# A change to a kernel

A Trainium2 kernel in raw Bass. Each change is traced through the code before it is run; then its result is given, and at the end why.

## The inputs

The reference program's inputs, by name, type and shape:

~~~text
x: float32 [16, 512, 128]
adj: float32 [512, 512]
L0_gnn_Wg0: float32 [128, 128]
L0_gnn_bg0: float32 [128]
L0_gnn_Wg1: float32 [128, 128]
L0_gnn_bg1: float32 [128]
L0_gnn_Wih: float32 [4, 512, 128]
L0_gnn_Whh: float32 [4, 512, 128]
L0_gnn_bih: float32 [4, 512]
L0_gnn_bhh: float32 [4, 512]
L1_gnn_alpha_train: float32 [512]
L1_gnn_w: float32 [128, 128]
L1_gnn_d: float32 [128]
L1_gnn_fc_in_w: float32 [128, 128]
L1_gnn_fc_in_b: float32 [128]
L2_gnn_W1: float32 [128, 128]
L2_gnn_b1: float32 [128]
L2_gnn_W2: float32 [128, 128]
L2_gnn_b2: float32 [128]
L3_gnn_W_lin: float32 [128, 128]
L3_gnn_W_val: float32 [128, 128]
L3_gnn_a: float32 [4, 32]
L3_gnn_W_out: float32 [128, 128]
L3_gnn_src: int32 [256]
L3_gnn_dst: int32 [256]
~~~

## The kernel

This version passes the check below. Parts that the changes do not touch are left out, as marked.

~~~python
from contextlib import ExitStack
import concourse.bass as bass
from concourse import mybir
F32 = mybir.dt.float32
I32 = mybir.dt.int32
ALU = mybir.AluOpType
ACT = mybir.ActivationFunctionType
AX = mybir.AxisListType
ds = bass.ds
P = 128
N = 512
C = N // P
# ... lines 13 to 17 left out
    def __init__(self, eng, sem, lag=0):
        self.eng, self.sem, self.lag, self.n = eng, sem, lag, 0
# ... lines 20 to 27 left out
    def wait(self, back=0):
# ... lines 29 to 40 left out
def take(eng, sem, n=1):
    eng.wait_ge(sem, n)
    eng.sem_inc(sem, -n)
def allocators(nc, ctx):
    def sb(name, shape, dt=F32):
        return ctx.enter_context(nc.sbuf_tensor(name, shape, dt))
    def ps(name, shape, dt=F32):
        return ctx.enter_context(nc.psum_tensor(name, shape, dt))
    def sem(name):
        return ctx.enter_context(nc.semaphore(name))
    return sb, ps, sem
def laplacian(nc, k, adj, x, ins):
    with ExitStack() as ctx:
        sb, ps, sem = allocators(nc, ctx)
        sums = sb("sums", [P, 8, C])
        dsel = sb("dsel", [P, C, P])
        dinv_row = ps("dinv_row", [P, N])
        turned = ps("turned", [P, 2, N])
# ... lines 59 to 70 left out
        def _(sp):
# ... lines 72 to 92 left out
            get(k.alpha[:], "L1_gnn_alpha_train", lambda w: w.rearrange("(o n) -> o n", o=1).broadcast_to([P, N]))
            for i, name in enumerate(("L3_gnn_src", "L3_gnn_dst")):
                get(k.edge_row[:, i, :], name, lambda w: w.rearrange("(o e) -> o e", o=1).broadcast_to([P, E]))
# ... lines 96 to 125 left out
        def _(dve):
            link = Link(dve, dve_link)
            rows, cols, diag, good, deg, root, inv, tmp = (sums[:, i, :] for i in range(8))
            dve.wait_ge(adj_loaded, 16)
            dve.wait_ge(consts, 3)
            link(dve.tensor_reduce(rows, k.adj[:], AX.X, ALU.add))
            for c in range(C):
                link(dve.tensor_tensor(dsel[:, c, :], k.adj[:, c, c * P:(c + 1) * P], k.ident[:], ALU.mult))
            link(dve.tensor_reduce(diag, dsel[:], AX.X, ALU.add))
# ... lines 135 to 138 left out
            link(dve.tensor_reduce(cols, k.adj_t[:], AX.X, ALU.add))
            link(dve.tensor_tensor(deg, rows, cols, ALU.add))
            link(dve.tensor_tensor(deg, deg, diag, ALU.subtract))
            link(dve.tensor_scalar(good, deg, 0.0, None, ALU.is_gt))
            link(dve.tensor_tensor(deg, deg, good, ALU.mult))
            link(dve.tensor_tensor(deg, deg, good, ALU.subtract))
            dve.tensor_scalar(deg, deg, 1.0, None, ALU.add).then_inc(deg_ready, 1)
            dve.wait_ge(root_ready, 1)
            link(dve.reciprocal(inv, root))
            link(dve.tensor_tensor(inv, inv, deg, ALU.mult))
            link(dve.tensor_tensor(root, root, inv, ALU.add))
            link(dve.tensor_scalar(root, root, 0.5, None, ALU.mult))
            link(dve.reciprocal(inv, root))
# ... lines 152 to 165 left out
NB = 32
DELTA = 2.0 ** -50
def tridiagonal(nc, k):
    with ExitStack() as ctx:
        sb, ps, sem = allocators(nc, ctx)
        BF16 = mybir.dt.bfloat16
        F16 = mybir.dt.float16
        PARTS = 3
# ... lines 174 to 177 left out
        scale = sb("scale", [P, 2], I32)
        largest = sb("largest", [P, 2])
        below = sb("below", [P, C, N])
        first = sb("first", [P, C, N])
        vwv = sb("vwv", [P, C, NB + 3, 4])
# ... lines 183 to 196 stand in the diff
        x_scaled = sb("x_scaled", [P, C])
        y_scaled = sb("y_scaled", [P, C])
        side = sb("side", [P, C])
        pp_sum = sb("pp_sum", [P, 2])
        sc = sb("sc", [P, 8])
        root = sb("root", [P, 1])
        tiny = sb("tiny", [P, 1])
        off_panel = sb("off_panel", [P, NB])
        tau_panel = sb("tau_panel", [P, NB])
        vw_t = sb("vw_t", [P, N])
        wv_t = sb("wv_t", [P, N])
# ... lines 208 to 214 stand in the diff
        opened = sem("panel_opened")
        norm_ready = sem("norm_ready2")
        coef_ready = sem("coef_ready")
        row_ready = sem("row_ready2")
        product_ready = sem("product_ready")
        dot_ready = sem("dot_ready")
        root_ready = sem("root_ready2")
        e_ready = sem("e_ready")
# ... lines 223 to 225 left out
        turned_ready = sem("turned_ready")
        sides_ready = sem("sides_ready")
        change_ready = sem("change_ready")
        cast_ready = sem("cast_ready")
        panel_kept = sem("panel_kept")
# ... lines 231 to 250 stand in the diff
            def mark(ins, *name):
                did[0] += 1
                ins.then_inc(dve_did, 1)
                pos[name] = did[0]
            def after(*name):
                dve.wait_ge(dve_did, pos[name])
            def after_all():
# ... lines 258 to 264 stand in the diff
            dve.wait_ge(largest_ready, 1)
            mark(dve.tensor_scalar(scale[:, 0:1], largest[:, 1:2].bitcast(I32), 0x7F800000, None, ALU.bitwise_and), "scale")
            after("scale")
            mark(dve.tensor_scalar(scale[:, 1:2], scale[:, 0:1], float(14 << 23), float(240 << 23), ALU.max, ALU.min), "scale")
            after("scale")
            mark(dve.tensor_scalar(scale[:, 0:1], scale[:, 1:2], -1.0, float(268 << 23), ALU.mult, ALU.add), "scale")
            after("scale")
            mark(dve.tensor_scalar(scale[:, 1:2], scale[:, 0:1], -1.0, float(254 << 23), ALU.mult, ALU.add), "scale")
            mark(dve.tensor_scalar(A[:], k.neg[:], scale[:, 0:1].bitcast(F32), -1.0, ALU.mult, ALU.mult), "A")
            after("clear")
            mark(dve.tensor_copy(vwv[:, :, 0, 2], first[:, :, 0]), "e", 0)
            after("A")
            mark(dve.tensor_tensor(y_scaled[:], A[:, :, 0], below[:, :, 0], ALU.mult), "x masked")
            after("x masked")
            mark(dve.scalar_tensor_tensor(out=vwv[:, :, 0, 1], in0=vwv[:, :, 0, 2], scalar=DELTA, in1=y_scaled[:],
                                          op0=ALU.mult, op1=ALU.add), "x", 0)
# ... lines 281 to 293 stand in the diff
            dve.nop().then_inc(opened, 1)
            def split(p, c0):
                if c0 == C - 1:
                    return
                o = c0 * P
                n_casts = sum(C - pc0 for pp, _, _, pc0 in panels if pp < p and pc0 < C - 1)
                for i, r in enumerate(range(c0, C)):
                    dve.wait_ge(cast_ready, n_casts + i + 1)
                    mark(dve.tensor_tensor(parts[:, 1, r, o:N], A[:, r, o:N], parts[:, 0, r, o:N], ALU.subtract), "split", p)
            rows_made = [0]
            def step(j, row, c0, last):
                n = C - c0
                here, there = j % 2, 1 - j % 2
                new = min(j, 2)
                x, e = vwv[:, c0:C, here, 1], vwv[:, c0:C, here, 2]
                x_next, e_next = vwv[:, c0:C, there, 1], vwv[:, c0:C, there, 2]
# ... lines 310 to 316 stand in the diff
                                             vwv[:, c0:C, 2 + first_pair:2 + first_pair + count, 0:2],
                                             by.rearrange("p (j t) -> p j t", t=2).unsqueeze(1).broadcast_to([P, n, count, 2]),
                                             ALU.mult)
# ... lines 320 to 379 stand in the diff
                    rows_made[0] += 1
                    dve.wait_ge(row_ready, rows_made[0])
                    mark(scaled(prod_e[:, c0:C, 1:1 + 2 * (j - 1)], 0, j - 1, row_e[:, 0:2 * (j - 1)]), "prod_e", row + 1)
                after("whole", row)
                mark(dve.scalar_tensor_tensor(out=y_scaled[:, c0:C], in0=whole, scalar=inv_nb, in1=mask, op0=ALU.mult,
                                              op1=ALU.mult), "y_scaled")
                if not last:
                    dve.wait_ge(column_ready, row + 2)
                    if j >= 2:
                        after("prod_e", row + 1)
# ... lines 390 to 395 stand in the diff
                dve.wait_ge(scaled_ready, row + 1)
# ... lines 397 to 410 stand in the diff
                                              op1=ALU.subtract), "w", row)
                if not last:
                    after("w", row)
                    x_on_pairs = on_pairs[:, c0:C, 0:2 * j + 2] if n > 1 else on_pairs_sum[:, 0:2 * j + 2].unsqueeze(1)
                    mark(dve.tensor_tensor(x_on_pairs.rearrange("p c (j t) -> p c j t", t=2), vwv[:, c0:C, 2:3 + j, 1:3],
                                           x_next.unsqueeze(2).unsqueeze(3).broadcast_to([P, n, j + 1, 2]), ALU.mult),
                         "on_pairs", row + 1)
                if n > 1 and not last:
                    after("on_pairs", row + 1)
                    mark(dve.tensor_reduce(on_pairs_sum[:, 0:2 * j + 2], on_pairs[:, c0:C, 0:2 * j + 2].rearrange("p c f -> p f c"),
                                           AX.X, ALU.add), "on_pairs", row + 1)
            changed = 0
            for p, base, steps, c0 in panels:
# ... lines 424 to 430 left out
                dve.tensor_copy(vw_t[0:4 * steps, o:N], change[0:4 * steps, 0, o:N]).then_inc(sides_ready, 1)
# ... lines 432 to 434 left out
                dve.sem_clear(dve_did)
                did[0] = 0
                dve.nop().then_inc(opened, 1)
                for r in range(c0, C):
                    changed += 1
                    dve.wait_ge(change_ready, changed)
                    mark(dve.tensor_tensor(A[:, r, o:N], A[:, r, o:N], change[:, r, o:N], ALU.add), "changed", p + 1, r)
                if p + 1 < len(panels):
                    split(p + 1, panels[p + 1][3])
            after_all()
            for c in range(C):
                mark(dve.tensor_tensor(first[:, c, 0:P], A[:, c, c * P:(c + 1) * P], k.ident[:], ALU.mult), "diag")
            after("diag")
            mark(dve.tensor_scalar(first[:, 0, P:2 * P], k.ident[:], A[:, C - 1, N - 2:N - 1], None, ALU.mult), "last")
            after("last")
            dve.nop().then_inc(set_up, 1)
            dve.wait_ge(set_up, 7)
            dve.wait_ge(panel_kept, len(panels))
            back = scale[:, 1:2].bitcast(F32)
            mark(dve.tensor_copy(k.off[:, N - 2:N - 1], change[:, 1, P - 1:P]), "off")
            mark(dve.tensor_scalar(k.diag[:], change[:, 0, :], back, None, ALU.mult), "diag")
            after("off")
# ... lines 457 to 459 left out
        def _(pool):
            link = Link(pool, pool_link)
            link(pool.memset(below[:], 1.0))
            link(pool.affine_select(out=first[:], in_=below[:], compare_op=ALU.is_equal, fill=0.0, base=-1,
# ... lines 464 to 466 left out
            for t, value in ((k.refl, 0.0), (k.tau, 0.0), (k.off, 0.0), (tiny, TINY * 1e-6)):
# ... lines 468 to 470 left out
            for p, base, steps, c0 in panels:
                n = C - c0
                pool.wait_ge(opened, p + 1)
                link(pool.memset(x_rest[:], 0.0))
                for j in range(steps):
                    row = base + j
                    here, there = j % 2, 1 - j % 2
                    x, x_next = vwv[:, c0:C, here, 1], vwv[:, c0:C, there, 1]
                    nb, whole = off_panel[:, j:j + 1], (y[:, c0:C] if n > 1 else corr_ae[:, 0, c0:C])
                    pool.wait_ge(dve_did, pos["inv_nb", row])
                    link(pool.tensor_scalar(x_scaled[:, c0:C], x, tau, inv_nb, ALU.mult, ALU.mult))
                    pool.tensor_tensor(x_scaled[:, c0:C], x_scaled[:, c0:C], below[:, c0:C, row + 1], ALU.mult)\
                        .then_inc(scaled_ready, 1)
                    pool.wait_ge(dve_did, pos["ae", row])
                    link(pool.tensor_tensor(side[:, c0:C], corr_ae[:, 1, c0:C], nb.broadcast_to([P, n]), ALU.mult))
# ... lines 486 to 492 stand in the diff
                            .then_inc(parts_ready, 1)
        @block.tensor
# ... lines 495 to 501 stand in the diff
                    last = pe.matmul(norm_of(n), vwv[:, c, j % 2, 1:2].broadcast_to([P, P]), vwv[:, c, j % 2, 1:3],
                                     start=(c == c0), stop=(c == C - 1))
                last.then_inc(norm_ready, 1)
            def coefs(row, j):
                pe.wait_ge(newest_ready, row - row // NB)
                pe.wait_ge(dve_did, pos["on_pairs", row])
                used = 2 * j + 2 * min(j, 2)
                pe.matmul(coef[:, 0:used], k.ones[:], on_pairs_sum[:, 0:used], start=True, stop=True).then_inc(coef_ready, 1)
            def row_of(row, count):
                c = (row + 1) // P
                pe.matmul(row_e[:, 0:2 * count].rearrange("p (j t) -> p j t", t=2), first[:, c, row:row + 1].broadcast_to([P, P]),
                          vwv[:, c, 2:2 + count, 1:3], start=True, stop=True).then_inc(row_ready, 1)
            def products(c0, rows):
                for r in rows:
                    for c in range(c0, C):
                        for i in range(HALVES):
                            last = pe.matmul(product[:, r, 0:PARTS], parts[:, i, c, r * P:(r + 1) * P], x_parts[:, c, :],
# ... lines 519 to 522 left out
            for p, base, steps, c0 in panels:
                n = C - c0
                for j in range(steps):
                    row = base + j
                    x_slot = j % 2
                    if row:
                        pe.wait_ge(e_ready, row)
                        pe.wait_ge(vt_ready, row)
                    if 2 <= j < steps - 1:
                        if j > 2:
# ... lines 533 to 539 stand in the diff
                    if n > 1:
                        if row:
                            pe.wait_ge(parts_ready, row)
                        middle = c0 + (1 if n > 2 else 0)
                        if n > 2:
# ... lines 545 to 547 left out
                        products(c0, range(middle, C)).then_inc(product_ready, 1)
                    else:
                        if j:
                            coefs(row, j)
                        pe.matmul(product[:, c0, 0:1], A[:, c0, c0 * P:N], vwv[:, c0, x_slot, 1:2],
                                  start=True, stop=True).then_inc(product_ready, 1)
                    if n > 1:
                        pe.wait_ge(dve_did, pos["pp", row])
                        pe.matmul(totals[:, 0:2], k.ones[:], pp_sum[:], start=True, stop=True).then_inc(dot_ready, 1)
                    else:
                        pe.wait_ge(dve_did, pos["pp", row])
                        pe.matmul(totals[:, 0:2], v[:, c0:C].broadcast_to([P, P]), corr_ae[:, :, c0], start=True, stop=True)\
# ... lines 560 to 562 left out
                pe.wait_ge(dve_did, pos["w", base + steps - 1])
                for i in range(2):
                    for c in range(c0, C):
                        last = pe.transpose(change[0:4 * steps, i, c * P:(c + 1) * P], window(c, i, steps), k.ident[:])
                last.then_inc(turned_ready, 1)
                pe.wait_ge(sides_ready, 2 * (p + 1))
                for r in range(c0, C):
                    pe.matmul(change[:, r, o:N], vw_t[0:4 * steps, r * P:(r + 1) * P], wv_t[0:4 * steps, o:N],
# ... lines 571 to 573 left out
            for c in range(C):
                pe.matmul(change[:, 0, c * P:(c + 1) * P], k.ones[:], first[:, c, 0:P], start=True, stop=True)
            pe.matmul(change[:, 1, 0:P], k.ones[:], first[:, 0, P:2 * P], start=True, stop=True).then_inc(set_up, 1)
        @block.scalar
        def _(act):
            def casts(p, c0, where):
# ... lines 580 to 582 left out
                for r in range(c0, C):
                    if p:
                        act.wait_ge(dve_did, pos["changed", p, r])
                    act.copy(parts[:, 0, r, o:N], A[:, r, o:N]).then_inc(cast_ready, 1)
            act.wait_ge(set_up, 5)
            act.wait_ge(opened, 1)
            for p, base, steps, c0 in panels:
                n = C - c0
                casts(p, c0, None)
                for j in range(steps):
                    row = base + j
                    if j == 0:
                        if n == 1:
                            act.wait_ge(dve_did, pos["changed", p, C - 1])
                        act.copy(prod_e[:, c0:C, 0], A[:, c0:C, row + 1]).then_inc(column_ready, 1)
                    act.wait_ge(norm_ready, row + 1)
                    act.activation(root[:], norm_of(n)[:, 0:1], ACT.Sqrt, bias=tiny[:]).then_inc(root_ready, 1)
                    act.copy(vwv[:, c0:C, 1 - j % 2, 2], first[:, c0:C, row + 1]).then_inc(e_ready, 1)
                    act.wait_ge(dve_did, pos["tau", row])
                    act.activation(vwv[:, c0:C, 2 + j, 0:3:2], v[:, c0:C].unsqueeze(2).broadcast_to([P, n, 2]), ACT.Copy,
                                   scale=tau).then_inc(vt_ready, 1)
                    act.wait_ge(vt_ready, row + 1)
                    act.activation(vt_half[:, c0:C], vwv[:, c0:C, 2 + j, 0], ACT.Copy, scale=0.5).then_inc(half_ready, 1)
# ... lines 606 to 614 stand in the diff
                        act.activation(on_pairs_sum[:, 2 * j + 2:2 * j + 2 + 2 * new].rearrange("p (j t) -> p j t", t=2),
                                       vwv[:, c, 3 + j - new:3 + j, 1:3], ACT.Copy, scale=first[:, c, row + 1:row + 2])\
                            .then_inc(newest_ready, 1)
                act.wait_ge(turned_ready, p + 1)
                act.copy(wv_t[0:4 * steps, c0 * P:N], change[0:4 * steps, 1, c0 * P:N]).then_inc(sides_ready, 1)
                act.activation(k.off[:, base:base + steps], off_panel[:, 0:steps], ACT.Copy, scale=-1.0)
                act.copy(k.tau[:, base:base + steps], tau_panel[:, 0:steps])
                act.copy(k.refl[:, c0:C, base:base + steps], vwv[:, c0:C, 2:2 + steps, 0])
# ... lines 623 to 629 left out
class Unit:
    def __init__(self, n, s, nb, nw, first, slot, t, gate0):
        self.n, self.s, self.nb, self.nw, self.first, self.slot, self.t, self.gate0 = n, s, nb, nw, first, slot, t, gate0
        self.size = nb * nw
        self.gates = [g for g in range(4) if t or g != 1]
        self.last = t == s - 1
def recurrent_units():
    units, gate = [], 0
    for s, nb in ((1, 1), (2, 2), (3, 2), (4, 4)):
        for i in range(B // nb // 2):
            for t in range(s):
                for slot in range(2):
                    u = Unit(len(units), s, nb, N // s, (2 * i + slot) * nb, slot, t, gate)
# ... lines 643 to 645 left out
def eigenvalues_and_recurrence(nc, k):
# ... lines 647 to 652 left out
    with ExitStack() as ctx:
        sb, ps, sem = allocators(nc, ctx)
# ... lines 655 to 673 left out
        whole = sb("whole", [P, 1])
# ... lines 675 to 692 left out
        total = ps("total", [P, N])
        both = ps("both_signs", [P, 2, N])
        lanes = ps("lanes", [P, N])
        ring = ps("gate_ps", [P, 4, N])
# ... lines 697 to 733 left out
        def windows(u):
            return k.h[:, u.first:u.first + u.nb, u.t:u.t + u.s * (u.nw - 1) + 1:u.s]
        def written(u):
            before = [v.n for v in units if v.s == u.s - 1 and v.last and v.first < u.first + u.nb and u.first < v.first + v.nb]
            return max(before) + 1
        @block.tensor
        def _(pe):
# ... lines 741 to 806 left out
            def recurrence():
                for u in units:
                    w = (u.s - 1) * 4
                    for p, g in enumerate(u.gates):
# ... lines 811 to 813 left out
                        elif p == 0:
# ... lines 815 to 868 left out
        def _(act):
            act.nop().then_inc(poly_free, 2)
            def weights():
                for j, to in enumerate((wih_t, whh_t)):
                    for s in range(4):
                        act.wait_ge(turned, j * 4 + s + 1)
                        act.copy(to[:, s * 4:s * 4 + 4, :], ring[:, s, :].rearrange("p (g r) -> p g r", r=P)).then_inc(unturned, 1)
                        yield 1
                act.wait_ge(turned, 9)
                act.copy(k.sq_t[:], ring[:, 0, :].rearrange("p (i m) -> p i m", m=P)).then_inc(unturned, 1)
                yield 1
                act.wait_ge(turned, 10)
                act.copy(k.cols[:], ring[:, 1, 0:36]).then_inc(unturned, 1)
# ... lines 882 to 885 left out
                act.copy(conv_bias[:], ring[:, 3, 0:D]).then_inc(bias_ready, 1)
                act.copy(rowsum[:], ring[0:1, 2, :]).then_inc(bias_ready, 1)
                yield 1
            def convolution():
                for i in range(B + 3):
                    if i < B:
# ... lines 892 to 894 left out
                        act.copy(spread[:, i % 2, :], ring[:, 0, :]).then_inc(conv_done[0], 1)
# ... lines 896 to 904 left out
                    if 0 <= b < B:
# ... lines 906 to 908 left out
                        act.copy(mixed[:, b % 2, :], ring[:, 2, :]).then_inc(conv_done[2], 1)
# ... lines 910 to 952 left out
        def _(pool):
# ... lines 954 to 957 left out
            for b in range(B):
                pool.wait_ge(conv_done[2], b + 1)
                here = mixed[:, b % 2, :].rearrange("p (c d) -> p c d", d=D)
                pool.tensor_tensor(here, here, conv_bias[:].unsqueeze(1).broadcast_to([P, C, D]), ALU.add).then_inc(mixed_ready, 1)
# ... lines 962 to 985 left out
        def _(dve):
# ... lines 987 to 999 left out
            link(dve.tensor_reduce(bound[:], span[:], AX.X, ALU.max))
# ... lines 1001 to 1008 left out
            link(dve.tensor_scalar(whole[:], k.node[:, 0:1], float(L), None, ALU.mult))
            link(dve.tensor_scalar(number[:], k.iota[:, 1:L + 1], whole[:], None, ALU.add))
# ... lines 1011 to 1015 left out
            def sweep():
# ... lines 1017 to 1019 left out
                for i in range(H // BLOCK // 4):
                    for turn in range(4):
                        b = turn % 2
                        for s in range(BLOCK):
                            row = i * (4 * BLOCK) + (turn * BLOCK + s)
                            last = s == BLOCK - 1
                            for way in range(2):
                                pair(dve.scalar_tensor_tensor(out=term[:, way, :], in0=flat, scalar=rows[:, way, row:row + 1],
                                                              in1=poly[:, b, way, s + 1, :], op0=ALU.subtract, op1=ALU.mult))
# ... lines 1029 to 1092 left out
def diffusion_terms(nc, k):
    dt = 1.0 / STEPS
    from math import comb
    with ExitStack() as ctx:
        sb, ps, sem = allocators(nc, ctx)
# ... lines 1098 to 1104 left out
        S, q, M = k.S, k.M, k.M
        bank = ps("diff_ps", [P, 8, N])
# ... lines 1107 to 1148 left out
        def _(act):
            act.activation(half[:], k.alpha[:], ACT.Sigmoid).then_inc(sig, 1)
# ... lines 1151 to 1163 left out
def vectors_and_diffusion(nc, k):
    with ExitStack() as ctx:
        sb, ps, sem = allocators(nc, ctx)
# ... lines 1167 to 1172 left out
        bank = ps("horner_ps", [P, 8, N])
# ... lines 1174 to 1181 left out
        root = sb("vroot", [P, C])
# ... lines 1183 to 1185 left out
        norm_ready = sem("norm_ready")
# ... lines 1187 to 1223 left out
        def _(pe):
            for n, step in enumerate(ORDER):
                kind, i = step[0], step[1]
                here = bank[:, n % 8, :]
                first = max(n - 7, needed(step) + 1)
                if first > 0:
                    pe.wait_ge(free, first)
# ... lines 1231 to 1246 left out
                elif kind == "bias":
                    for nt in range(C):
                        there = here[:, nt * D:(nt + 1) * D]
# ... lines 1250 to 1256 left out
                else:
                    q, g, nt = step
                    def ahead(c):
# ... lines 1260 to 1262 left out
                    if g < 2:
                        pe.wait_ge(free, max(first, place[q, g + 1, 0] + 1))
# ... lines 1265 to 1278 left out
        def _(act):
            for n, step in enumerate(ORDER):
                kind, i = step[0], step[1]
                here = bank[:, n % 8, :]
                if step == (B // 4 - 1, 1, 0):
                    act.wait_ge(norm_ready, 1)
                    act.activation(root[:], norm[:], ACT.Sqrt).then_inc(root_ready, 1)
# ... lines 1286 to 1299 left out
                act.copy(to, here).then_inc(free, 1)
        @block.vector
        def _(dve):
# ... lines 1303 to 1358 left out
            dve.tensor_reduce(norm[:], gam[:], AX.X, ALU.add).then_inc(norm_ready, 1)
# ... lines 1360 to 1363 left out
            tol, se, ae = one[:, 2:3], one[:, 3:4], one[:, 4:5]
# ... lines 1365 to 1412 left out
def back_transform(nc, k):
    LEVELS = 7
    with ExitStack() as ctx:
        sb, ps, sem = allocators(nc, ctx)
# ... lines 1417 to 1443 left out
        def _(pe):
            turn = [0]
            def mine(last):
                turn[0] += 1
                last.then_inc(pe_done, 1)
                pe.wait_ge(dve_done, turn[0])
# ... lines 1450 to 1488 left out
        def _(dve):
            turn = [0]
            def theirs():
                turn[0] += 1
                dve.wait_ge(pe_done, turn[0])
# ... lines 1494 to 1540 left out
def add_turned(nc, k):
    with ExitStack() as ctx:
        _, ps, sem = allocators(nc, ctx)
        bank = ps("turn_back", [P, 4, N])
# ... lines 1545 to 1562 left out
def layer_norm(nc, k, tag, out=None):
    R = C * B
    with ExitStack() as ctx:
        sb, _, sem = allocators(nc, ctx)
        mean = sb("mean" + tag, [P, R])
        var = sb("var" + tag, [P, R])
        root = sb("root" + tag, [P, R])
# ... lines 1570 to 1578 left out
        def _(act):
# ... lines 1580 to 1583 left out
            act.activation(root[:], var[:], ACT.Sqrt).then_inc(root_ready, 1)
        @block.vector
        def _(dve):
            link = Link(dve, dve_link)
            per = lambda t, c: t[:, c * B:(c + 1) * B]
            for c in range(C):
                link(dve.tensor_reduce(per(mean, c), k.x[:, c], AX.X, ALU.add))
                link(dve.tensor_scalar(per(mean, c), per(mean, c), 1.0 / D, None, ALU.mult))
                dve.tensor_tensor(k.x[:, c], k.x[:, c], per(mean, c).unsqueeze(2).broadcast_to([P, B, D]),
                                  ALU.subtract).then_inc(centred, 1)
# ... lines 1594 to 1609 left out
class Moments:
    def __init__(self, nc, ctx, k, tag):
        sb, _, sem = allocators(nc, ctx)
        self.k = k
        self.neg_mean = sb("neg_mean" + tag, [P, C * B])
        self.squares = sb("squares" + tag, [P, C * B])
        self.root = sb("root" + tag, [P, C * B])
# ... lines 1617 to 1627 left out
    def sums(self, act, tiles):
# ... lines 1629 to 1632 left out
        first = self.n
        if first:
            act.wait_ge(self.squared, first)
        for j, (c, b) in enumerate(tiles):
            i = c * B + b
            act.wait_ge(self.summed, first + j + 1)
            act.activation(self.junk[:, 4 + j, :], self.k.x[:, c, b, :], ACT.Square, bias=self.neg_mean[:, i:i + 1],
                           accum_out=self.squares[:, i:i + 1]).then_inc(self.squared, 1)
        self.n += len(tiles)
    def act_root(self, act):
        act.wait_ge(self.var_ready, 1)
        act.activation(self.root[:], self.squares[:], ACT.Sqrt).then_inc(self.root_ready, 1)
    def dve_scale(self, dve):
        dve.wait_ge(self.squared, C * B)
        dve.tensor_scalar(self.squares[:], self.squares[:], 1.0 / D, 1e-5, ALU.mult, ALU.add).then_inc(self.var_ready, 1)
        dve.wait_ge(self.root_ready, 1)
        dve.reciprocal(self.root[:], self.root[:]).then_inc(self.link, 1)
        dve.wait_ge(self.link, 1)
        dve.tensor_tensor(self.shift[:], self.neg_mean[:], self.root[:], ALU.mult).then_inc(self.scale_ready, 1)
# ... lines 1652 to 1666 left out
def turn_x(nc, k):
    with ExitStack() as ctx:
        _, ps, sem = allocators(nc, ctx)
        bank = ps("turn_x", [P, 4, N])
# ... lines 1671 to 1688 left out
        def _(act):
            for b in range(1, B, 2):
                act.wait_ge(ready, b + 1)
                act.copy(k.h[:, b, :], bank[:, b % 4, :]).then_inc(used_act, 1)
# ... lines 1693 to 1696 left out
def spectral(nc, k):
    with ExitStack() as ctx:
        sb, ps, sem = allocators(nc, ctx)
# ... lines 1700 to 1711 left out
        bank = [ps(f"sp{i}", [P, 2, N]) for i in range(4)]
# ... lines 1713 to 1769 left out
        def _(dve):
# ... lines 1771 to 1774 left out
            for i in range(B + 2):
# ... lines 1776 to 1781 left out
                if 0 <= b:
                    dve.wait_ge(ready[2], b + 1)
                    dve.tensor_tensor(res[:, :, b, :], bank[2][:, b % 2, :].rearrange("p (c d) -> p c d", d=D),
                                      bias[:].unsqueeze(1).broadcast_to([P, C, D]), ALU.add).then_inc(done[2], 1)
# ... lines 1786 to 1841 left out
def attention(nc, k, out):
    with ExitStack() as ctx:
        sb, ps, sem = allocators(nc, ctx)
# ... lines 1845 to 1876 left out
        def _(pe):
            turn = [0]
            def theirs():
                turn[0] += 1
                pe.wait_ge(dve_done, turn[0])
# ... lines 1882 to 1899 left out
            pe.wait_ge(dve_done, turn[0])
            for b in range(0, B, 2):
                if b >= 4:
                    pe.wait_ge(dve_done, turn[0] + b // 2 - 1)
# ... lines 1904 to 1906 left out
            pe.wait_ge(dve_done, turn[0])
# ... lines 1908 to 1911 left out
            for e in range(EC):
                for g in range(B // 4):
                    if e * 4 + g >= 2:
                        pe.wait_ge(dve_done, turn[0] + e * 4 + g - 1)
# ... lines 1916 to 1920 left out
            pe.wait_ge(dve_done, turn[0])
            n = 0
            for b in range(0, B, 2):
                for h in range(HEADS):
                    if n >= 2:
                        pe.wait_ge(dve_done, turn[0] + n - 1)
# ... lines 1927 to 1930 left out
            pe.wait_ge(dve_done, turn[0])
# ... lines 1932 to 1938 left out
            for i in range(B + 1):
                if i < B:
                    if i >= 2:
                        pe.wait_ge(dve_done, turn[0] + i - 1)
# ... lines 1943 to 1945 left out
                if i >= 1:
                    b = i - 1
                    pe.wait_ge(dve_done, turn[0] + b + 1)
# ... lines 1949 to 1966 left out
        def _(dve):
            link = Link(dve, dve_link)
            turn = [0]
            def theirs():
                turn[0] += 1
                dve.wait_ge(pe_done, turn[0])
# ... lines 1973 to 2046 left out
        sb, _, sem = allocators(nc, ctx)
# ... lines 2048 to 2062 left out
        k.alpha = sb("alpha", [P, N])
# ... lines 2064 to 2072 left out
            k.tau = sb("tau", [P, N])
# ... lines 2074 to 2085 left out
                k.S = sb("S", [P, C, N])
# ... lines 2087 to 2091 left out
        sb, _, _ = allocators(nc, ctx)
# ... lines 2093 to 2117 left out
~~~

## The check

Each version is built for the chip and then run in the instruction-level simulator with its race detector on. The run must end, and the outputs must be finite and agree with the reference within bounds. A version can fail by a data race, a semaphore race, a deadlock, NaN or inf, wrong values, a read of memory that it has not written, or a refusal by the build. The simulator fills memory that was never written with NaN and refuses most reads of bytes that still belong to an earlier tile. The race detector takes semaphore waits and drains, with what follows from them, as order. Queue order serves between TensorE's matmuls and transposes, except in the row-tile case below; on another engine it does not order a compute instruction's write after an earlier compute instruction's read, whatever the distance. It also counts as data races, when nothing orders them, two engines on one PSUM bank and 32-partition quadrant, reads included; two matmuls from different row tiles of one tiling mode into one bank and quadrant; and two Pool instructions in which different Q7 cores both read or both write the same 16 partitions, the cores being counted from each operand's start partition. A wait on an engine's compute instruction covers its earlier compute instructions. Most reads of SBUF or PSUM bytes last written under another tensor's name are refused, padding included.

## Change 1, to the kernel above

~~~diff
--- before.py
+++ after.py
@@ -183,14 +183,15 @@
         x_parts = sb("x_parts", [P, C, PARTS], BF16)
         x_rest = sb("x_rest", [P, C])
         prod = sb("prod_x", [P, C, 2 * NB])
-        xx = sb("xx", [P, 2, C])
+        squares = sb("squares_of_x", [P, C])
         on_pairs = sb("x_on_pairs", [P, C, 2 * NB])
         on_pairs_sum = sb("x_on_pairs_sum", [P, 2 * NB + 4])
         ae_terms = sb("ae_terms", [P, C, 5])
         xx_sum = sb("xx_sum", [P, 2])
         prod_e = sb("prod_e", [P, C, 2 * NB + 1])
         corr_ae = sb("corr_ae", [P, 2, C])
-        v_y_ae = sb("v_y_ae", [P, 2, C, PARTS + 1])
+        v_y = sb("v_y", [P, C, PARTS + 1])
+        v_ae = sb("v_ae", [P, C])
         y = sb("y", [P, C])
         vt_half = sb("vt_half", [P, C])
         v = sb("v", [P, C])
@@ -208,7 +209,7 @@
         change = ps("change", [P, C, N])
         row_e = ps("row_e", [P, 2 * NB])
         coef = ps("coef", [P, 2 * NB + 4])
-        product = ps("product", [P, C, PARTS])
+        product = ps("product", [P, C, PARTS + 1])
         totals = ps("totals", [P, 4])
         set_up = sem("set_up")
         dve_did = sem("tri_dve_did")
@@ -231,20 +232,20 @@
         pool_link = sem("tri_pool_link")
         scaled_ready = sem("x_scaled_ready")
         side_ready = sem("side_ready")
-        x0_ready = sem("x0_ready")
+        alpha_ready = sem("alpha_ready")
         parts_ready = sem("x_parts_ready")
         newest_ready = sem("newest_ready")
         size_ready = sem("size_ready")
         largest_ready = sem("largest_ready")
         block = ctx.enter_context(nc.Block())
-        q, q2, sgn, inv_nb, tau, k2, half_alpha = (sc[:, i:i + 1] for i in range(7))
+        inv_s, near_one, turn, inv_nb, tau, k2, turned_root = (sc[:, i:i + 1] for i in range(7))
         v1, v2 = totals[:, 0:1], totals[:, 1:2]
         panels = [(p, p * NB, min(NB, HOUSE - p * NB), p * NB // P) for p in range(N // NB)]
         pos = {}
         def window(c, start, steps):
             return vwv[:, c].rearrange("p j t -> p (j t)")[:, 8 + start:8 + start + 4 * steps]
         def norm_of(n):
-            return totals[:, 2:4] if n >= 3 else change[:, 0, 0:2]
+            return totals[:, 2:4] if n >= 2 else change[:, 0, 0:2]
         @block.vector
         def _(dve):
             did = [0]
@@ -258,7 +259,6 @@
                 dve.wait_ge(dve_did, did[0])
             dve.wait_ge(set_up, 5)
             mark(dve.memset(vwv[:], 0.0), "clear")
-            mark(dve.memset(v_y_ae[:], 0.0), "clear")
             mark(dve.tensor_reduce(row_size[:], k.neg[:], AX.X, ALU.add, apply_absolute_value=True), "row size")
             after("row size")
             dve.tensor_reduce(largest[:, 0:1], row_size[:], AX.X, ALU.max).then_inc(size_ready, 1)
@@ -281,13 +281,13 @@
             mark(dve.scalar_tensor_tensor(out=x_parts[:, :, 0], in0=vwv[:, :, 0, 2], scalar=DELTA, in1=y_scaled[:],
                                           op0=ALU.mult, op1=ALU.add), "x0")
             after("x0")
-            mark(dve.tensor_tensor(xx[:], vwv[:, :, 0, 1:3].rearrange("p c t -> p t c"),
-                                   vwv[:, :, 0, 1].unsqueeze(1).broadcast_to([P, 2, C]), ALU.mult), "xx")
+            mark(dve.tensor_tensor_reduce(squares[:], vwv[:, :, 0, 1], vwv[:, :, 0, 1], 1.0, 0.0, ALU.mult, ALU.add,
+                                          xx_sum[:, 0:1]), "xx", 0)
+            mark(dve.tensor_tensor(xx_sum[:, 1:2], vwv[:, 0, 0, 1:2], first[:, 0, 0:1], ALU.mult), "alpha")
             mark(dve.tensor_tensor(x_rest[:], vwv[:, :, 0, 1], x_parts[:, :, 0], ALU.subtract), "x_rest")
             mark(dve.tensor_tensor(x_parts[:, :, 1], vwv[:, :, 0, 1], x_parts[:, :, 0], ALU.subtract), "x1")
             after("x1")
             mark(dve.tensor_tensor(x_parts[:, :, 2], x_rest[:], x_parts[:, :, 1], ALU.subtract), "x2", 0)
-            mark(dve.tensor_reduce(xx_sum[:], xx[:], AX.X, ALU.add), "xx", 0)
             after_all()
             dve.sem_clear(dve_did)
             did[0] = 0
@@ -310,7 +310,7 @@
                 s, alpha = norm_of(n)[:, 0:1], norm_of(n)[:, 1:2]
                 nb, h = off_panel[:, j:j + 1], tau_panel[:, j:j + 1]
                 mask = below[:, c0:C, row + 1]
-                corr, ae = corr_ae[:, 0, c0:C], corr_ae[:, 1, c0:C]
+                corr, ae = product[:, c0:C, PARTS] if n > 1 else corr_ae[:, 0, c0:C], corr_ae[:, 1, c0:C]
                 w = vwv[:, c0:C, 2 + j, 1]
                 def scaled(out, first_pair, count, by):
                     return dve.tensor_tensor(out.rearrange("p c (j t) -> p c j t", t=2),
@@ -320,60 +320,51 @@
                 def pair_terms():
                     dve.wait_ge(coef_ready, row - row // NB)
                     mark(scaled(prod[:, c0:C, 0:2 * j], 0, j, coef[:, 0:2 * j]), "prod")
+                dve.wait_ge(norm_ready, row + 1)
+                mark(dve.tensor_scalar(turn, alpha, 0.0, 0.5, ALU.is_lt, ALU.subtract), "turn")
+                mark(dve.reciprocal(inv_s, s), "inv_s")
+                after("inv_s")
                 dve.wait_ge(root_ready, row + 1)
-                mark(dve.reciprocal(q, root[:]), "q")
-                mark(dve.tensor_scalar(sgn, alpha, 0.0, 0.5, ALU.is_ge, ALU.subtract), "sgn")
-                after("q")
-                mark(dve.scalar_tensor_tensor(out=q2, in0=q, scalar=s, in1=root[:], op0=ALU.mult, op1=ALU.add), "q2")
-                after("sgn")
-                mark(dve.tensor_tensor(half_alpha, sgn, alpha, ALU.mult), "half_alpha")
+                mark(dve.scalar_tensor_tensor(out=near_one, in0=root[:], scalar=inv_s, in1=root[:], op0=ALU.mult, op1=ALU.mult),
+                     "near_one")
+                mark(dve.tensor_tensor(turned_root, root[:], turn, ALU.mult), "turned_root")
                 if j == 0:
                     dve.wait_ge(panel_kept, row // NB)
                     dve.wait_ge(column_ready, row + 1)
                     mark(dve.tensor_reduce(ae, prod_e[:, c0:C, 0:1], AX.X, ALU.add), "ae", row)
-                elif n <= 2:
-                    pair_terms()
-                after("q2")
-                mark(dve.tensor_tensor(nb, q2, sgn, ALU.mult), "nb")
-                after("half_alpha")
-                mark(dve.scalar_tensor_tensor(out=h, in0=q2, scalar=half_alpha, in1=s, op0=ALU.mult, op1=ALU.add), "h")
-                if j and n > 2:
-                    pair_terms()
+                after("turned_root")
+                mark(dve.scalar_tensor_tensor(out=nb, in0=near_one, scalar=-3.0, in1=turned_root, op0=ALU.add, op1=ALU.mult), "nb")
                 after("nb")
                 mark(dve.scalar_tensor_tensor(out=v[:, c0:C], in0=e, scalar=nb, in1=x, op0=ALU.mult, op1=ALU.add), "v")
+                mark(dve.scalar_tensor_tensor(out=h, in0=nb, scalar=alpha, in1=s, op0=ALU.mult, op1=ALU.add), "h")
+                mark(dve.reciprocal(inv_nb, nb), "inv_nb", row)
+                if j:
+                    pair_terms()
+                after("h")
+                mark(dve.reciprocal(tau, h), "tau", row)
                 if j:
                     mark(scaled(ae_terms[:, c0:C, 1:1 + 2 * new], j - new, new, coef[:, 2 * j:2 * j + 2 * new]), "ae_new")
-                after("h")
-                mark(dve.reciprocal(tau, h), "tau", row)
-                dve.wait_ge(e_ready, row + 1)
-                mark(dve.reciprocal(inv_nb, nb), "inv_nb", row)
-                if j:
                     after("prod")
                     mark(dve.tensor_reduce(corr, prod[:, c0:C, 0:2 * j], AX.X, ALU.add), "corr")
                     after("ae_new")
                     mark(dve.tensor_reduce(ae, ae_terms[:, c0:C, 0:1 + 2 * new], AX.X, ALU.add), "ae", row)
+                elif n == 1:
+                    mark(dve.memset(corr, 0.0), "corr")
+                if n > 1:
+                    columns = PARTS + 1 if j else PARTS
+                    after("ae", row)
+                    mark(dve.tensor_tensor_reduce(v_ae[:, c0:C], ae, v[:, c0:C], 1.0, 0.0, ALU.mult, ALU.add, pp_sum[:, 1:2]),
+                         "v_ae")
+                    dve.wait_ge(product_ready, row + 1)
+                    mark(dve.tensor_tensor_reduce(v_y[:, c0:C, 0:columns], product[:, c0:C, 0:columns],
+                                                  v[:, c0:C].unsqueeze(2).broadcast_to([P, n, columns]), 1.0, 0.0,
+                                                  ALU.mult, ALU.add, pp_sum[:, 0:1]), "pp", row)
+                    mark(dve.tensor_reduce(y[:, c0:C], product[:, c0:C, 0:columns], AX.X, ALU.add), "whole", row)
+                    whole = y[:, c0:C]
                 else:
-                    mark(dve.memset(corr, 0.0), "corr")
-                after("corr")
-                if n > 1:
-                    after("ae", row)
-                    mark(dve.tensor_tensor(v_y_ae[:, :, c0:C, PARTS], corr_ae[:, :, c0:C],
-                                           v[:, c0:C].unsqueeze(1).broadcast_to([P, 2, n]), ALU.mult), "v_corr_ae")
-                    dve.wait_ge(product_ready, row + 1)
-                    mark(dve.tensor_tensor(v_y_ae[:, 0, c0:C, 0:PARTS], product[:, c0:C, :],
-                                           v[:, c0:C].unsqueeze(2).broadcast_to([P, n, PARTS]), ALU.mult), "v_y")
-                    mark(dve.tensor_reduce(y[:, c0:C], product[:, c0:C, :], AX.X, ALU.add), "y_base")
-                    after("v_y")
-                    mark(dve.tensor_reduce(pp_sum[:], v_y_ae[:, :, c0:C, :].rearrange("p t c i -> p t (c i)"), AX.X, ALU.add),
-                         "pp", row)
-                else:
+                    after("corr")
                     dve.wait_ge(product_ready, row + 1)
                     mark(dve.tensor_tensor(corr, product[:, c0, 0:1], corr, ALU.add), "pp", row)
-                if n > 1:
-                    after("y_base")
-                    mark(dve.tensor_tensor(y[:, c0:C], y[:, c0:C], corr, ALU.add), "whole", row)
-                    whole = y[:, c0:C]
-                else:
                     whole = corr
                     pos["whole", row] = pos["pp", row]
                 if not last and j >= 2:
@@ -390,6 +381,7 @@
                     mark(dve.tensor_reduce(ae_terms[:, c0:C, 0], prod_e[:, c0:C, 0:1 + 2 * max(j - 1, 0)], AX.X, ALU.add),
                          "ae_old", row + 1)
                 after("y_scaled")
+                dve.wait_ge(e_ready, row + 1)
                 mark(dve.scalar_tensor_tensor(out=y_scaled[:, c0:C], in0=e_next, scalar=-DELTA, in1=y_scaled[:, c0:C],
                                               op0=ALU.mult, op1=ALU.add), "y_kept")
                 after("y_kept")
@@ -397,14 +389,14 @@
                 dve.wait_ge(dot_ready, row + 1)
                 mark(dve.scalar_tensor_tensor(out=x_next, in0=x_scaled[:, c0:C], scalar=v1, in1=y_scaled[:, c0:C],
                                               op0=ALU.mult, op1=ALU.subtract), "x", row + 1)
+                if n > 1:
+                    mark(dve.scalar_tensor_tensor(out=x_parts[:, c0:C, 0], in0=x_scaled[:, c0:C], scalar=v1, in1=y_scaled[:, c0:C],
+                                                  op0=ALU.mult, op1=ALU.subtract), "x0", row + 1)
+                    after("x", row + 1)
+                    mark(dve.tensor_tensor_reduce(squares[:, c0:C], x_next, x_next, 1.0, 0.0, ALU.mult, ALU.add, xx_sum[:, 0:1]),
+                         "xx", row + 1)
+                mark(dve.scalar_tensor_tensor(out=k2, in0=nb, scalar=v2, in1=v1, op0=ALU.mult, op1=ALU.add), "k2")
                 dve.wait_ge(half_ready, row + 1)
-                mark(dve.scalar_tensor_tensor(out=k2, in0=nb, scalar=v2, in1=v1, op0=ALU.mult, op1=ALU.add), "k2")
-                if n >= 3:
-                    after("x", row + 1)
-                    mark(dve.tensor_tensor(xx[:, :, c0:C], vwv[:, c0:C, there, 1:3].rearrange("p c t -> p t c"),
-                                           x_next.unsqueeze(1).broadcast_to([P, 2, n]), ALU.mult), "xx")
-                    after("xx")
-                    mark(dve.tensor_reduce(xx_sum[:], xx[:, :, c0:C], AX.X, ALU.add), "xx", row + 1)
                 dve.wait_ge(side_ready, row + 1)
                 after("k2")
                 mark(dve.scalar_tensor_tensor(out=w, in0=vt_half[:, c0:C], scalar=k2, in1=side[:, c0:C], op0=ALU.mult,
@@ -486,7 +478,11 @@
                     pool.wait_ge(dve_did, pos["whole", row])
                     pool.tensor_tensor(side[:, c0:C], side[:, c0:C], whole, ALU.add).then_inc(side_ready, 1)
                     if n > 1:
-                        pool.wait_ge(x0_ready, row + 1)
+                        pool.wait_ge(dve_did, pos["x", row + 1])
+                        ahead = (row + 2) // P
+                        pool.tensor_tensor(xx_sum[:, 1:2], vwv[:, ahead, there, 1:2], first[:, ahead, row + 1:row + 2], ALU.mult)\
+                            .then_inc(alpha_ready, 1)
+                        pool.wait_ge(dve_did, pos["x0", row + 1])
                         link.start(pool.tensor_tensor(x_parts[:, c0:C, 1], x_next, x_parts[:, c0:C, 0], ALU.subtract))
                         link(pool.tensor_tensor(x_rest[:, c0:C], x_next, x_parts[:, c0:C, 0], ALU.subtract))
                         pool.tensor_tensor(x_parts[:, c0:C, 2], x_rest[:, c0:C], x_parts[:, c0:C, 1], ALU.subtract)\
@@ -495,7 +491,7 @@
         def _(pe):
             def norm(j, c0):
                 n = C - c0
-                if n >= 3:
+                if n >= 2:
                     pe.matmul(norm_of(n), k.ones[:], xx_sum[:], start=True, stop=True).then_inc(norm_ready, 1)
                     return
                 for c in range(c0, C):
@@ -533,7 +529,9 @@
                             pe.wait_ge(dve_did, pos["prod_e", row])
                         row_of(row + 1, j - 1)
                     if j:
-                        pe.wait_ge(dve_did, pos["x" if n <= 2 else "xx", row])
+                        pe.wait_ge(dve_did, pos["x" if n == 1 else "xx", row])
+                    if row and n > 1:
+                        pe.wait_ge(alpha_ready, row)
                     norm(j, c0)
                     if j == 0:
                         pe.wait_ge(dve_did, pos["split", p] if n > 1 else pos["changed", p, C - 1])
@@ -606,9 +604,6 @@
                     if j + 1 < steps:
                         act.wait_ge(dve_did, pos["ae_old" if j else "ae", row])
                         act.copy(prod_e[:, c0:C, 0], A[:, c0:C, row + 2]).then_inc(column_ready, 1)
-                    if n > 1:
-                        act.wait_ge(dve_did, pos["x", row + 1])
-                        act.copy(x_parts[:, c0:C, 0], vwv[:, c0:C, 1 - j % 2, 1]).then_inc(x0_ready, 1)
                     if j + 1 < steps:
                         c, new = (row + 2) // P, min(j + 1, 2)
                         act.wait_ge(dve_did, pos["w", row])
~~~

### Trace

1. The diff, in order:
   - Buffers: `xx` becomes `squares` [P, C]; `v_y_ae` is split into `v_y` [P, C, PARTS + 1] and `v_ae` [P, C].
   - PSUM: `product` grows from [P, C, 3] to [P, C, 4].
   - Semaphores: `x0_ready` goes, `alpha_ready` comes. The `sc` slots are renamed.
   - `norm_of` uses `totals[:, 2:4]` for n >= 2 instead of n >= 3.
   - Set-up: the memset of `v_y_ae` goes. `xx_sum` is filled by a `tensor_tensor_reduce` and a product with `first`.
   - `step`: `corr` for n > 1 moves from SBUF `corr_ae` to PSUM `product[:, c0:C, PARTS]`. The scalar chain, the dot-product sums and `whole` are rewritten.
   - The `e_ready` wait moves later. Vector now writes `x_parts[..., 0]` and the squares.
   - Pool writes `xx_sum[:, 1:2]` and increments `alpha_ready`; it waits on "x" and "x0".
   - PE: `norm` takes the `xx_sum` matmul for n >= 2 and waits on `alpha_ready`.
   - Scalar loses its copy to `x_parts` and the `x0_ready` increment.

2. Sizes. `product` holds 4 × 4 × 4 = 64 bytes per partition, within one 2 KiB bank. `change` takes four banks (4 × 512 fp32), and `row_e`, `coef`, `product`, `totals` are one small tensor each. SBUF does not grow. No space question arises.

3. Scalar chain. For alpha >= 0, `turn` is 0 - 0.5 = -0.5 and `turned_root` is -root/2. `near_one` = root·root/s is close to 1, so `nb` = (near_one - 3)·(-root/2), close to +root. The old form gave q2·sgn, close to 2·root·0.5 = root, the same sign. `h = nb*alpha + s` matches the old `q2*half_alpha + s`. Are the reads ordered? `after("inv_s")` covers the earlier `turn`, and `after("turned_root")` covers `near_one`. `h` has `nb` in SBUF, `s` as its one PSUM tensor and `alpha` as a pointer scalar, and the Trainium skill's PSUM page limits a Vector instruction to one PSUM tensor input, pointer scalars not counted. This closes.

4. Can `inv_s` be infinite? `x` carries DELTA·e with DELTA = 2^-50, so s stays above zero in fp32 (2^-100 is normal). Closed by the `scalar=DELTA` and `scalar=-DELTA` lines.

5. `xx_sum` columns. Column 0 is written by Vector under "xx", column 1 by Pool after `pool.wait_ge(dve_did, pos["x", row + 1])`. PE waits for both when j > 0: `pos["xx", row]` and `alpha_ready` >= row. The old content is read by the norm matmul of row, whose `norm_ready` Vector awaited at the top of `step`, and Pool's "x" wait follows from that. Initial column 1 comes from the "alpha" mark before `after_all()`. At j = 0 of a later panel, "xx" was issued before the panel's `opened` step, while `alpha_ready` is waited for explicitly. Each read has a writer.

6. `x_parts[..., 0]` is now written by Vector from `x_scaled`, `v1`, `y_scaled`, and Pool waits on "x0". The previous row's products have read `x_parts` before `product_ready`, which Vector has awaited by then. Rounding to BF16 comes from the same expression as `x_next`. This closes.

7. Moving `dve.wait_ge(e_ready, row + 1)` later: `e_next` is first read in "y_kept", directly after the new position. `e` of the current row was awaited one row earlier. Closed.

8. Does the bank of `product` stay single-engine while PE writes it? The new `corr` writer is
   `mark(dve.tensor_reduce(corr, prod[:, c0:C, 0:2 * j], AX.X, ALU.add), "corr")`
   with `corr = product[:, c0:C, PARTS]` for n > 1. Its predecessors are `after("prod")`, and `pair_terms` with `dve.wait_ge(coef_ready, row - row // NB)`. The wait `dve.wait_ge(product_ready, row + 1)` stands only later, before the "pp" instruction.

9. Row 0 (j = 0, n = 4): `if j:` is false, so nothing is written to column 3, and `columns` is 3. Vector touches `product` only after `product_ready` >= 1. Clean.

10. Row 1 (j = 1, n = 4, c0 = 0, middle = 1). `coef_ready` must reach 1. For n > 1 the call to `coefs` is in the left-out lines just before `products(middle, C)`: the printed text between `if n > 2:` and that line is the only place left for it, because the other printed call belongs to n == 1. After it PE issues `products(c0, range(middle, C)).then_inc(product_ready, 1)`: rows 1 to 3, four chunks each, HALVES parts, writing `product[:, r, 0:3]` over all 128 partitions.

11. Vector sees `coef_ready` = 1 when the coefs matmul finishes. It computes "prod" and "ae_new", then writes `product[:, 0:4, 3]`. PE meanwhile writes `product[:, 1..3, 0:3]`. Is there a wait joining the two? PE's waits before these products are `e_ready`, `vt_ready`, `parts_ready`, `newest_ready`, `pos["on_pairs", row]`, "xx" and `alpha_ready`, all about earlier work, none about "corr" of row 1. Vector has no `product_ready` >= 2 yet. Neither side orders the other.

12. Disjoint columns do not help. The Trainium skill's PSUM page says a TensorE write and a VectorE write to one bank and 32-partition quadrant collide even at different addresses. Here all four quadrants of one bank are shared, and the check counts that as a data race. The `has_written` bits are not the issue: `first_mm` clears bits, not data. In the old code `corr` was SBUF, and Vector first touched `product` after its wait.

13. Remaining places. For n = 2 the same overlap holds with all products after `coefs`. At the last step of a panel, Pool's new waits on `pos["x", row + 1]` and "x0" come after its `side_ready`, so only lines left out before `dve.sem_clear(dve_did)` could order them ahead of the clear; that is undecided and first matters at row 31, after row 1. For n = 1, `corr` stays in `corr_ae`, with `memset` at j = 0, and `after("corr")` precedes its use.

14. Weighing. Arithmetic, buffers and the new semaphore hold on the printed lines. The unordered Vector write into PE's `product` bank occurs already at row 1 on every schedule, earlier than the possible clear race at panel end. The builder's acceptance of `tensor_tensor_reduce` cannot be contradicted from the lines. The forecast is a data race by PSUM bank conflict at row 1.

Verdict before the run: it fails with a data race (chance of passing: 4 in 100).

### Result

The version failed with a data race.

~~~text
PsumBankConflict: PSUM bank conflict (core 0): DVE READ(totals) and the earlier Activation READ(totals) both use PSUM bank 7, partitions 0-31, and nothing orders them: the earlier instruction is Activation instruction #7 and engine DVE is only synchronized with Activation instructions through #5.
Prior Instruction I-47684 : ACT Activation wait:S[norm_ready2]>=1 out=[dt.float32@root_set:[[1, 128], [1, 1]]] in=[dt.float32@totals_set+2:[[4, 128], [1, 1]], dt.float32@tiny_set:[[1, 128], [1, 1]], 1, 0] func=ActivationFunctionType.Sqrt  update:S[root_ready2]++1
Current Instruction I-255 : DVE TensorScalarPtr wait:S[norm_ready2]>=1 out=[dt.float32@sc_set+2:[[8, 128], [1, 1]]] in=[dt.float32@totals_set+3:[[4, 128], [1, 1]], 0, 0.5] op0=AluOpType.is_lt reverse0=False op1=AluOpType.subtract reverse1=False apply_transpose=False is_tensor_scalar_addr=False is_scalar_tensor_tensor=False is_tensor_tensor_scan=False negate_second_output=False  update:S[tri_dve_did]++1
~~~

## Trying a fix

DVE `I-255` ("turn") reads `totals` column 3 while Activation's Sqrt, instruction #7, reads column 2 of bank 7; both wait only for `norm_ready`, and DVE knows Activation through #5. The change put "turn" and "inv_s" ahead of the `root_ready` wait; that wait must precede both. Kindred slips: "xx" now precedes "k2", so PE's next norm may write `totals` while "k2" reads it; `corr` enters `product` before `product_ready` (steps 8 and 11); Pool's "inv_nb" wait no longer covers `tau`, now marked later; Pool's new "x" and "x0" waits are likely unordered before `dve.sem_clear(dve_did)`. The repair supplies these orders by moving the wait and "k2", waiting for `product_ready`, then "tau", then `parts_ready`. Keeping `corr` in `product` preserves the fused sum.

~~~diff
--- before.py
+++ after.py
@@ -321,9 +321,8 @@
                     dve.wait_ge(coef_ready, row - row // NB)
                     mark(scaled(prod[:, c0:C, 0:2 * j], 0, j, coef[:, 0:2 * j]), "prod")
-                dve.wait_ge(norm_ready, row + 1)
+                dve.wait_ge(root_ready, row + 1)
                 mark(dve.tensor_scalar(turn, alpha, 0.0, 0.5, ALU.is_lt, ALU.subtract), "turn")
                 mark(dve.reciprocal(inv_s, s), "inv_s")
                 after("inv_s")
-                dve.wait_ge(root_ready, row + 1)
                 mark(dve.scalar_tensor_tensor(out=near_one, in0=root[:], scalar=inv_s, in1=root[:], op0=ALU.mult, op1=ALU.mult),
                      "near_one")
@@ -346,4 +345,6 @@
                     mark(scaled(ae_terms[:, c0:C, 1:1 + 2 * new], j - new, new, coef[:, 2 * j:2 * j + 2 * new]), "ae_new")
                     after("prod")
+                    if n > 1:
+                        dve.wait_ge(product_ready, row + 1)
                     mark(dve.tensor_reduce(corr, prod[:, c0:C, 0:2 * j], AX.X, ALU.add), "corr")
                     after("ae_new")
~~~

placeholder Chance of passing: 1 in 100.

The patched version failed with a data race.

~~~text
RaceCondition: Single-core race (core 0)
READ(sc) without proper synchronization with prior op WRITE(sc) which is DVE instruction #70, but this READ is only synchronized with DVE instructions through #69.
Prior Instruction I-270 : DVE Reciprocal wait:S[tri_dve_did]>=12 out=[dt.float32@sc_set+4:[[8, 128], [1, 1]]] in=[dt.float32@tau_panel_set:[[32, 128], [1, 1]]]  update:S[tri_dve_did]++1
Current Instruction I-26257 :  PL TensorScalarPtr wait:S[tri_dve_did]>=13 out=[dt.float32@x_scaled_set:[[4, 128], [1, 4]]] in=[dt.float32@vwv_set+1:[[560, 128], [140, 4]], dt.float32@sc_set+4:[[8, 128], [1, 1]], dt.float32@sc_set+3:[[8, 128], [1, 1]]] op0=AluOpType.mult reverse0=False op1=AluOpType.mult reverse1=False apply_transpose=False is_tensor_scalar_addr=False is_scalar_tensor_tensor=False is_tensor_tensor_scan=False negate_second_output=False  update:S[tri_pool_link]++1
~~~

### A second try, on top of the first

The first cause stood: the `totals` conflict is gone. The first patch fell short, however: it supplied only the `root_ready` and `product_ready` orders and left out three it named. The new message is one of those. The Pool instruction `I-26257` reads `sc` column 4, `tau`, after `wait:S[tri_dve_did]>=13`, synchronized through DVE #69; `I-270`, the reciprocal of `tau_panel`, is #70. The change marks "inv_nb" before "tau", so Pool's wait on "inv_nb" stops one short; waiting on "tau" covers both. Still open: "k2" reads `totals` after "xx" releases PE's norm, so it must precede "xx"; and Pool's waits on "x" and "x0" after its last `side_ready` need `parts_ready` awaited before `dve.sem_clear(dve_did)`.

~~~diff
--- before.py
+++ after.py
@@ -391,4 +391,5 @@
                 mark(dve.scalar_tensor_tensor(out=x_next, in0=x_scaled[:, c0:C], scalar=v1, in1=y_scaled[:, c0:C],
                                               op0=ALU.mult, op1=ALU.subtract), "x", row + 1)
+                mark(dve.scalar_tensor_tensor(out=k2, in0=nb, scalar=v2, in1=v1, op0=ALU.mult, op1=ALU.add), "k2")
                 if n > 1:
                     mark(dve.scalar_tensor_tensor(out=x_parts[:, c0:C, 0], in0=x_scaled[:, c0:C], scalar=v1, in1=y_scaled[:, c0:C],
@@ -397,5 +398,4 @@
                     mark(dve.tensor_tensor_reduce(squares[:, c0:C], x_next, x_next, 1.0, 0.0, ALU.mult, ALU.add, xx_sum[:, 0:1]),
                          "xx", row + 1)
-                mark(dve.scalar_tensor_tensor(out=k2, in0=nb, scalar=v2, in1=v1, op0=ALU.mult, op1=ALU.add), "k2")
                 dve.wait_ge(half_ready, row + 1)
                 dve.wait_ge(side_ready, row + 1)
@@ -426,4 +426,6 @@
                     dve.wait_ge(parts_ready, base + steps)
                 after_all()
+                if C - c0 > 1:
+                    dve.wait_ge(parts_ready, base + steps)
                 dve.sem_clear(dve_did)
                 did[0] = 0
@@ -471,5 +473,5 @@
                     x, x_next = vwv[:, c0:C, here, 1], vwv[:, c0:C, there, 1]
                     nb, whole = off_panel[:, j:j + 1], (y[:, c0:C] if n > 1 else corr_ae[:, 0, c0:C])
-                    pool.wait_ge(dve_did, pos["inv_nb", row])
+                    pool.wait_ge(dve_did, pos["tau", row])
                     link(pool.tensor_scalar(x_scaled[:, c0:C], x, tau, inv_nb, ALU.mult, ALU.mult))
                     pool.tensor_tensor(x_scaled[:, c0:C], x_scaled[:, c0:C], below[:, c0:C, row + 1], ALU.mult)\
~~~

Waiting on "tau" covers the earlier "inv_nb". "k2" before "xx" ends the Vector reads of `totals` before PE's next norm. Pool adds one to `parts_ready` per row while n > 1, so `base + steps` is reached and no cycle forms: Pool's last waits need only "x" and "x0", both marked earlier. What remains is a Vector-written `product` column beside matmul groups, and left-out lines at the panel end; both seem mild. Chance of passing: 77 in 100.

The patched version passed the check.

The passing run bears out the orders together; in the second patch only the "tau" wait answers a reported race. The patch cures the reported faults; it was not run on a chip. It gives up Vector's overlap with the Sqrt and `corr`'s with the products. The added `parts_ready` wait may be needless: the hunk's own context shows `dve.wait_ge(parts_ready, base + steps)` already standing before `after_all()`, under a condition that is not printed, so the try's "Still open" is not shown for the clear. The first cause's "by moving the wait and "k2"" is false of its patch, which left "k2" in place and added neither the "tau" wait nor the `parts_ready` wait.

## Why change 1 failed

The check decides the first fault: two engines on one PSUM bank and quadrant conflict, reads included. Before the change, the `root_ready` wait preceded these reads. The second rule is that a wait covers marks up to its own; "tau" formerly preceded "inv_nb". The Trainium skill's PSUM page measured ScalarE-read against VectorE-read raising `PSUM_COLLISION`, with mostly wrong data, so a chip is harmed when the reads overlap; this kernel on a chip was not run.

The trace in hindsight. The outcome was reached by a wrong cause: the trace blamed the `corr` write into `product`, while the run stopped on `totals`. No step found the reported pair, nor the Pool read of `tau` that the next run reported.

Step 3 decided the miss. "Are the reads ordered?" was closed with "This closes" after Vector's own marks only; the Sqrt reading `totals` under the same `norm_ready` was not compared, and neither was Pool's wait on "inv_nb", now marked ahead of "tau".

Step 5 looked at the `xx_sum` columns and missed that "k2" still reads `totals` after "xx".

Step 14: the forecast "at row 1" is false; the first conflict is at row 0, bank 7. Step 9's "Clean" holds for `product` only.

Step 10 placed `coefs` in left-out lines by inference, and steps 11 and 12 and the n = 2 part of step 13 rest on it. No run reported the `product` conflict or the one of "k2" with PE's norm; the patched version keeps `corr` there, written after `product_ready`. Step 13's `sem_clear` doubt was not tested alone: the patched version adds a `parts_ready` wait before the clear, but its hunk prints the same wait already there just above `after_all()`. The condition on that earlier wait is not printed.

To carry over. When a Vector wait is moved from a Scalar instruction's completion to the matmul feeding both engines, check that Vector's PSUM reads are still ordered before or after Scalar's read of the same bank and quadrant, even if the columns differ and both only read. When marks are reordered, check that each other engine's wait still names the latest mark it needs, or a later one.
